# A change to a kernel

A Trainium2 kernel in Tile for eight cores. Each change is traced through the code before it is run; then its result is given, and at the end why.

## The inputs

From the reference program:

~~~python
kernel_name = 'mk_seq_postln_d1_jaxref_r4_233e1b'
_drawn_inputs = setup_float32
def setup_float32(seed: int=0):
    np.random.seed(seed)
    _w = jnp.asarray
    def _L0_attn_setup():
        import jax, jax.numpy as jnp
        import numpy as np
        D_MODEL = 512
        HEADS = 16
        HEAD_DIM = D_MODEL // HEADS
        key = jax.random.key(0)
        k1, k2, k3 = jax.random.split(key, 3)
        B, S = (1, 512)
        x = jax.random.normal(k1, (B, S, D_MODEL), dtype=jnp.float32)
        Wqkv_w = jax.random.normal(k2, (D_MODEL + 2 * HEAD_DIM, D_MODEL), dtype=jnp.float32) * D_MODEL ** (-0.5)
        Wqkv_b = jnp.zeros((D_MODEL + 2 * HEAD_DIM,), dtype=jnp.float32)
        out_w = jax.random.normal(k3, (D_MODEL, D_MODEL), dtype=jnp.float32) * D_MODEL ** (-0.5)
        out_b = jnp.zeros((D_MODEL,), dtype=jnp.float32)
        return {'x': x, 'Wqkv_w': Wqkv_w, 'Wqkv_b': Wqkv_b, 'out_w': out_w, 'out_b': out_b}
    _L0_attn_in = _L0_attn_setup()
    def _L0_ffn_setup():
        import jax, jax.numpy as jnp
        import numpy as np
        B, S, D, E, FF, TOPK = (4, 512, 512, 8, 128, 2)
        key = jax.random.key(0)
        k0, k1, k2, k3, k4 = jax.random.split(key, 5)
        x = jax.random.normal(k0, (B, S, D), dtype=jnp.float32)
        router_w = jax.random.normal(k1, (E, D), dtype=jnp.float32) * 0.02
        w1 = jax.random.normal(k2, (E, D, FF), dtype=jnp.float32) * 0.02
        w2 = jax.random.normal(k3, (E, FF, D), dtype=jnp.float32) * 0.02
        w3 = jax.random.normal(k4, (E, D, FF), dtype=jnp.float32) * 0.02
        return {'x': x, 'router_w': router_w, 'w1': w1, 'w2': w2, 'w3': w3}
    _L0_ffn_in = _L0_ffn_setup()
    _d = {'L0_attn_x': _L0_attn_in['x'], 'L0_attn_Wqkv_w': _L0_attn_in['Wqkv_w'], 'L0_attn_Wqkv_b': _L0_attn_in['Wqkv_b'], 'L0_attn_out_w': _L0_attn_in['out_w'], 'L0_attn_out_b': _L0_attn_in['out_b'], 'L0_ffn_router_w': _L0_ffn_in['router_w'], 'L0_ffn_w1': _L0_ffn_in['w1'], 'L0_ffn_w2': _L0_ffn_in['w2'], 'L0_ffn_w3': _L0_ffn_in['w3']}
    _x0 = _d['L0_attn_x']
    _d['L0_attn_x'] = jax.random.normal(jax.random.fold_in(jax.random.key(0), 1), (2, 2048, 512), dtype=_x0.dtype)
    del _x0
    return _d
def setup_float32(seed=0):
    import zlib
    import numpy as np
    out = dict(_drawn_inputs(seed))
    spreads = {'L0_attn_Wqkv_b': (0.0, 0.1), 'L0_attn_out_b': (0.0, 0.1)}
    factors = {'L0_ffn_router_w': 3.723, 'L0_ffn_w1': 3.29, 'L0_ffn_w2': 3.215, 'L0_ffn_w3': 3.214}
    for name, (base, spread) in spreads.items():
        noise = np.random.default_rng([zlib.crc32(name.encode()), seed]).standard_normal(out[name].shape)
        drawn = base * np.exp(spread * noise) if base else spread * noise
        out[name] = jnp.asarray(drawn.astype(out[name].dtype))
    for name, factor in factors.items():
        out[name] = (out[name] * factor).astype(out[name].dtype)
    return out
def setup_inputs():
    return {k: jnp.asarray(v).astype(jnp.bfloat16) for k, v in setup_float32(0).items()}
~~~

## The kernel

This version passes the check below. Parts that the changes do not touch are left out, as marked.

~~~python
from collections import deque
import numpy as np
import ml_dtypes
import concourse.bass as bass
import concourse.tile as tile
from concourse import mybir
from concourse.libnrt import PhysicalAddress, get_dma_mask_from_physical, logical_to_physical_core_id
F32 = mybir.dt.float32
F16 = mybir.dt.float16
BF = mybir.dt.bfloat16
ACTF = mybir.ActivationFunctionType
OP = mybir.AluOpType
SHIFT = 50.0
REC_LO, REC_HI = 1e-33, 1e30
SCALE = 32.0 ** -0.5
NODE_CORES = 128
NWARM = 15
WARM = 1.3
ET = mybir.EngineType
def input_shard_spec():
    return {"L0_attn_x": ("core_a", None, None)}
def _masks():
    m = np.zeros((4, 128, 32), np.float32)
    for c in range(4):
        for d in range(4):
            for p in range(32):
                for q in range(32):
                    ok = p < q or (p == q and (d == 0 or c + d >= 4))
                    m[c, 32 * d + p, q] = 1.0 if ok else 0.0
    return m.astype(ml_dtypes.bfloat16)
def _score_masks():
    i = np.arange(128)
    m = np.zeros((4, 128, 4, 128), np.float32)
    for c in range(4):
        for d in range(4):
            ok = i[None, :] <= i[:, None] if d == 0 or c + d >= 4 else i[None, :] < i[:, None]
            m[c, :, d, :] = np.where(ok, 0.0, -1e30)
    return m.reshape(4, 128, 512).astype(ml_dtypes.bfloat16)
def kernel(tc, ins, outs):
# ... lines 40 to 45 left out
    PSUM = bass.MemoryType.PSUM
    mask_dram = nc.inline_tensor(_masks(), name="diag_masks")
    smask_dram = nc.inline_tensor(_score_masks(), name="score_masks")
    slow_dram = nc.dram_tensor("slow_out", [8, 128, 2048], BF)
    id16_dram = nc.inline_tensor(np.eye(128, dtype=np.float16), name="ident16")
    idb_dram = nc.inline_tensor(np.eye(128).astype(ml_dtypes.bfloat16), name="identb")
    iota_dram = nc.inline_tensor(np.tile(np.arange(8, dtype=np.float32), (128, 1)), name="iota8")
    with (
        tc.tile_pool(name="const", bufs=1) as cp,
        tc.tile_pool(name="work", bufs=2) as wp,
        tc.tile_pool(name="moe", bufs=3) as mp,
        tc.tile_pool(name="probs", bufs=8) as pp,
        tc.tile_pool(name="psS", bufs=3, space=PSUM) as psS,
        tc.tile_pool(name="psA", bufs=1, space=PSUM) as psA,
        tc.tile_pool(name="psM", bufs=1, space=PSUM) as psM,
    ):
        def const(shape, dt, name):
            return cp.tile(shape, dt, name=name)
# ... lines 64 to 73 left out
        ) as cc:
# ... lines 75 to 84 left out
            bq = const([128, 4], BF, "bq")
            mask = const([128, 32], BF, "mask")
            obb = const([128, 512], BF, "obb")
            own = const([128, 4, 512], BF, "own")
# ... lines 89 to 95 left out
            nc.scalar.dma_start(ident16[:], id16_dram[:, :])
            nc.scalar.dma_start(bkv[:], bqkv[512:576].unsqueeze(0).broadcast_to([128, 64]))
            wq_v = wqkv[0:512, :].rearrange("(g p) d -> p g d", p=128)
            with tc.manual_schedule(engines={ET.SP}):
# ... lines 100 to 104 left out
                nc.sync.dma_start(wqn[:, 2:4], wq_v[:, 2:4])
                nc.sync.dma_start(mask[:], mask_dram[bass.ds(c_sp, 1)].rearrange("o p q -> (o p) q"))
            warm = const([128, 256], BF, "warm")
            eps = const([128, 1], F32, "eps")
            nc.gpsimd.memset(eps[:], 1e-5)
            mhalf = const([128, 1], F32, "mhalf")
            nc.gpsimd.memset(mhalf[:], -0.5)
            onesc = const([128, 1], BF, "onesc")
            nc.gpsimd.memset(onesc[:], 1.0)
            ones1 = const([1, 128], BF, "ones1")
            nc.gpsimd.memset(ones1[:], 1.0)
            Vx = const([128, 4, 4, 33], F16, "Vx")
            nc.gpsimd.memset(Vx[:], 1.0)
            VM = const([128, 16, 33], F16, "VM")
            nc.gpsimd.memset(VM[:], 1.0)
            Pd = {}
            for m in range(1, 4):
                for a in range(6):
                    t = const([128, 2, 2, 128], BF, f"Pd{m}_{a}")
                    nc.gpsimd.memset(t[:, :, :, 0:32 * m], 0.0)
                    Pd[m, a] = t
            def sbank(dt=F32):
                n = 512 if dt == F32 else 1024
                return psS.tile([128, 2, n], dt, name="S", tag="S")
            deferred = []
            nextq = []
            scales = []
            def run_scales(k):
                for f in scales[:k]:
                    scales.remove(f)
                    f()
            def flush():
                for f in deferred[:]:
                    deferred.remove(f)
                    f()
            def run_next():
                for f in nextq[:]:
                    nextq.remove(f)
                    f()
            def run_all():
                while deferred or nextq or scales:
                    run_scales(9)
                    flush()
                    run_next()
            def mtile(dt=F32):
                return psM.tile([128, 512 if dt == F32 else 1024], dt, name="M", tag="M")[:]
            accb = psA.tile([128, 512], F32, name="accb")
            cols = [0.0]
            def mm(o, lhsT, rhs, **kw):
                cols[0] += int(np.prod(o.shape[1:])) * lhsT.shape[0] / 128
                nc.tensor.matmul(o, lhsT=lhsT, rhs=rhs, **kw)
            def tp(o, i, ident):
                cols[0] += int(np.prod(o.shape[1:]))
                nc.tensor.transpose(o, i, ident)
            def keep_warm(n, o=None):
                for _ in range(n):
                    mm(accb[:, 264:512] if o is None else o[:, 0:248], lhsT=warm[:, 0:128], rhs=warm[:, 0:248], start=False, stop=True, skip_group_check=True)
            man = tc.manual_schedule(engines={ET.PE, ET.Activation, ET.DVE})
            man.__enter__()
            nc.vector.memset(warm[:], 0.25)
            own_slot = [None] + [nc.vector.snap((pid_v // 4) * 4 + (pid_v + dl) % 4) for dl in range(1, 4)]
            early = const([128, 1], BF, "early")
            nc.vector.tensor_copy(early[:], warm[:, bass.ds(own_slot[1], 1)])
            mm(accb[:], lhsT=warm[:, 0:128], rhs=warm[:].unsqueeze(1).broadcast_to([128, 2, 256]), start=True, stop=True, skip_group_check=True)
            keep_warm(NWARM)
            xT = const([128, 4, 512], BF, "xT")
            wkvT = const([128, 4, 64], BF, "wkvT")
            wqT = const([128, 4, 512], BF, "wqT")
            ps = mtile(BF)
            for k in range(4):
                tp(ps[:, k * 64:(k + 1) * 64], wkvn[:, k * 128:(k + 1) * 128], identb[0:64, 0:64])
            nc.vector.tensor_copy(wkvT[:].rearrange("p k e -> p (k e)"), ps[:, 0:256])
            keep_warm(4)
            def halves(dst, src, g):
                if g % 2 == 0:
                    nc.scalar.copy(dst, src)
                else:
                    nc.vector.tensor_copy(dst, src)
            for j in range(4):
# ... lines 184 to 186 left out
                halves(xT[:, :, j * 128:(j + 1) * 128], ps.rearrange("p (k t) -> p k t", k=4), j)
                keep_warm(2 if j == 1 else 0)
            def wq_t(g, ps):
                for k in range(4):
                    tp(ps[:, k * 128:(k + 1) * 128], wqn[:, g, k * 128:(k + 1) * 128], identb[:])
                halves(wqT[:, :, g * 128:(g + 1) * 128], ps[:, 0:512].rearrange("p (k e) -> p k e", k=4), int(g == 1))
            wq_t(0, sbank(BF)[:, 0])
            wq_t(1, sbank(BF)[:, 0])
            pskv = mtile()
            for j in range(4):
                for k in range(4):
                    mm(pskv[:, j * 64:(j + 1) * 64], lhsT=xT[:, k, j * 128:(j + 1) * 128], rhs=wkvT[:, k, :],
                       start=(k == 0), stop=(k == 3), skip_group_check=True)
            nc.vector.tensor_tensor(
                kvn[:].rearrange("p (j e) -> p j e", j=4), pskv[:, 0:256].rearrange("p (j e) -> p j e", j=4),
                bkv[:].unsqueeze(1).broadcast_to([128, 4, 64]), op=OP.add)
            with tc.high_priority():
                cc.remote_dma_broadcast_einops(kvall[:], kvn[:], remote_sem=cc.sems[0], repeat="R p f -> S p R f")
            cc.wait_inc(cc.sems[0], 16, acquire=[kvall[:]])
            KT = const([128, 4, 512], F16, "KT")
            KM = const([128, 16, 128], F16, "KM")
            QT = const([128, 4, 512], F16, "QT")
# ... lines 209 to 212 left out
            def repeat_k(dl, kv):
                kvr = kv.rearrange("p (j e) -> p j e", j=4)
                nc.vector.tensor_copy(kr[:, dl], kvr[:, :, 0:32].unsqueeze(2).broadcast_to([128, 4, 4, 32]))
                nc.gpsimd.tensor_copy(Vx[:, dl, :, 0:32], kvr[:, :, 32:64])
            def build_k(dl, pst):
                for j in range(4):
                    mm(pst[:, j * 128:(j + 1) * 128], lhsT=kr[:, dl, j].rearrange("p r e -> p (r e)"),
                       rhs=ident16[:], start=True, stop=True, skip_group_check=True)
                inst = nc.vector.tensor_copy(KT[:, dl, :], pst)
                km[dl] = nc.gpsimd.tensor_copy(KM[:, :, 32 * dl:32 * dl + 32], KT[:, dl, :].rearrange("p (b i) -> p b i", i=32))
                return inst
# ... lines 224 to 226 left out
            keep_warm(2)
            def q_proj(s, g0, g1, ps):
                for g in range(g0, g1):
                    for k in range(4):
                        mm(ps[:, g * 128:(g + 1) * 128], lhsT=wqT[:, k, g * 128:(g + 1) * 128], rhs=xT[:, k, 128 * s:128 * s + 128],
                           start=(k == 0), stop=(k == 3), skip_group_check=True)
                nc.vector.tensor_tensor(
                    QT[:, g0:g1, 128 * s:128 * s + 128], ps[:, g0 * 128:g1 * 128].rearrange("p (g t) -> p g t", t=128),
                    bqf[:, g0:g1].unsqueeze(2).broadcast_to([128, g1 - g0, 128]), op=OP.add)
            kt0 = build_k(0, mtile())
            q_proj(2, 0, 2, sbank()[:, 0])
            q_proj(3, 0, 2, sbank()[:, 0])
            kvm = const([128, 3, 256], F16, "kvm")
            arrived = []
            def remote_kv():
                for dl in range(1, 4):
                    arrived.append(nc.vector.tensor_copy(kvm[:, dl - 1, :].unsqueeze(1), kvall[:, bass.ds(own_slot[dl], 1), :]))
                    repeat_k(dl, kvm[:, dl - 1, :])
            xb = const([128, 4, 512], F32, "xb")
            xb16 = const([128, 512], F16, "xb16")
            def early_loads():
                with tc.manual_schedule(engines={ET.SP}):
                    d = nc.sync.dma_start(own[:], ow[:, :].rearrange("(k p) e -> p k e", p=128))
                    tc.add_manual_dep(d.ins, kt0.ins.name, mybir.DependencyInfo(mybir.DependencyClass.Sync, mybir.DependencyReason.DATA), reason="after the K/V exchange starts")
                    nc.sync.dma_start(rwn[:], rw[:, :])
                    nc.sync.dma_start(obb[:], ob[0:512].unsqueeze(0).broadcast_to([128, 512]))
                    nc.sync.dma_start(iota8[:], iota_dram[:, :])
                    nc.sync.dma_start(w1s[:], w1[:, :, :].rearrange("e (p k) f -> p e k f", k=4))
            def late_loads():
                with tc.manual_schedule(engines={ET.SP}):
                    d = nc.sync.dma_start(w3s[:], w3[:, :, :].rearrange("e (p k) f -> p e k f", k=4))
                    tc.add_manual_dep(d.ins, arrived[0].ins.name, mybir.DependencyInfo(mybir.DependencyClass.Sync, mybir.DependencyReason.DATA), reason="after the K/V exchange")
                    nc.sync.dma_start(w2s[:], w2[:, :, :].rearrange("e p d -> p e d"))
            def build_vm(ps):
                for dl in range(4):
                    for m in range(4):
                        mm(ps[32 * dl:32 * dl + 32, 128 * m:128 * m + 128], lhsT=ident16[:, 32 * m:32 * m + 32], rhs=Vx[:, dl, :, 0:32],
                           start=True, stop=True, skip_group_check=True)
                nc.vector.tensor_copy(VM[:, :, 0:32].rearrange("p (j m) e -> p m j e", m=4), ps.rearrange("p (m j e) -> p m j e", m=4, j=4))
            owT = const([128, 4, 512], BF, "owT")
            rwT = const([128, 4, 8], BF, "rwT")
            def prep_ow(g):
                def f():
                    ps = ctile(BF)
                    for k in range(4):
                        tp(ps[:, k * 128:(k + 1) * 128], own[:, k, g * 128:(g + 1) * 128], identb[:])
                    with tc.high_priority():
                        nc.vector.tensor_copy(owT[:, g, :], ps[:, 0:512])
                return f
            def prep_rw():
                ps = ctile(BF)
                for k in range(4):
                    tp(ps[:, k * 8:(k + 1) * 8], rwn[:, bass.ds(k, 128, 4)], identb[0:8, 0:8])
                nc.vector.tensor_copy(rwT[:].rearrange("p k e -> p (k e)"), ps[:, 0:32])
            steps = []
            done = {}
            second = []
            now = [0]
            def add_bg(slot, new):
                for name, kind, deps, fn in new:
                    steps.append(((slot, name), kind, [((slot, d), g) for d, g in deps], fn, now[0]))
            def run_bg(kind):
                for st in sorted(steps, key=lambda st: st[0][1] != "oproj"):
                    name, k, deps, fn, born = st
                    if k in kind and now[0] > born and all(d in done and now[0] - done[d] >= g for d, g in deps):
                        steps.remove(st)
                        done[name] = now[0]
                        print("bg", now[0], name)
                        fn()
                        return True
                return False
            def ctile(dt=F32):
                return sbank(dt)[:, 0]
            rec = const([128, 4, 16], F32, "rec")
            ctx = const([128, 4, 512], F16, "ctx")
            osb = const([128, 4, 512], BF, "osb")
            out_v = out.rearrange("b (s p c) d -> b s p c d", s=4, p=128, c=4)
            def rstd(mv):
                rs = wp.tile([128, 1], F32, name="rs")
                nc.vector.tensor_scalar(rs[:], mv[:, 1:2], 1e-5, None, op0=OP.add)
                rs2 = wp.tile([128, 1], F32, name="rs2")
                nc.gpsimd.tensor_tensor(rs2[:], rs[:], mhalf[:], op=OP.pow)
                return rs2
            def normalize(dst, src, stats, then=None):
                mv = wp.tile([128, 2], F32, name="mv")
                nc.vector.bn_aggr(mv[:], stats[:])
                rs2 = rstd(mv)
                def scale():
                    nc.vector.tensor_scalar(dst, src, mv[:, 0:1], rs2[:], op0=OP.subtract, op1=OP.mult)
                    if then:
                        then()
                scales.append(scale)
            def ctx_t(st, s, hh, ps):
                for g in (2 * hh, 2 * hh + 1):
                    tp(ps[:, g * 128:(g + 1) * 128], ctx[:, s, g * 128:(g + 1) * 128], ident16[:])
            def router_mm(st, ps):
                for k in range(4):
                    mm(ps[:, 0:8], lhsT=st["x1T"][:, k, :], rhs=rwT[:, k, :], start=(k == 0), stop=(k == 3))
            def router_copy(ps):
                sc = wp.tile([128, 8], F32, name="sc")
                nc.vector.tensor_copy(sc[:], ps[:, 0:8])
                return sc
            def router_top2(st, sc, eng):
                m8 = wp.tile([128, 8], F32, name="m8")
                nc.vector.max(m8[:], sc[:])
                ix = wp.tile([128, 8], mybir.dt.uint32, name="ix")
                nc.vector.max_index(ix[:], m8[:], sc[:])
                d = wp.tile([128, 1], F32, name="d")
                eng.tensor_tensor(d[:], m8[:, 1:2], m8[:, 0:1], op=OP.subtract)
                ixf = wp.tile([128, 2], F32, name="ixf")
                eng.tensor_copy(ixf[:], ix[:, 0:2])
                st["h"] = wp.tile([128, 8, 128], BF, name="h")
                def weigh():
                    e = wp.tile([128, 1], F32, name="e")
                    nc.scalar.activation(e[:], d[:], ACTF.Exp)
                    den = wp.tile([128, 1], F32, name="den")
                    eng.tensor_scalar(den[:], e[:], 2.0, 2.0, op0=OP.mult, op1=OP.add)
                    def gates():
                        p1 = wp.tile([128, 1], F32, name="p1")
                        nc.vector.reciprocal(p1[:], den[:])
                        p2 = wp.tile([128, 1], F32, name="p2")
                        eng.tensor_tensor(p2[:], p1[:], e[:], op=OP.mult)
                        g1 = wp.tile([128, 8], F32, name="g1")
                        eng.tensor_scalar(g1[:], iota8[:], ixf[:, 0:1], p1[:], op0=OP.is_equal, op1=OP.mult)
                        g2 = wp.tile([128, 8], F32, name="g2")
                        eng.tensor_scalar(g2[:], iota8[:], ixf[:, 1:2], p2[:], op0=OP.is_equal, op1=OP.mult)
                        st["G"] = wp.tile([128, 8], F16, name="G")
                        eng.tensor_tensor(st["G"][:], g1[:], g2[:], op=OP.add)
                    nextq.append(gates)
                deferred.append(weigh)
            def up_mm(st, ws, es, ps):
                for i, e in enumerate(es):
                    for k in range(4):
                        mm(ps[:, i * 128:(i + 1) * 128], lhsT=ws[:, e, k, :], rhs=st["x1T"][:, k, :],
                           start=(k == 0), stop=(k == 3), skip_group_check=True)
            def gate_tp(st, es, ps):
                for i, e in enumerate(es):
                    tp(ps[:, i * 128:(i + 1) * 128], st["G"][:, e:e + 1].broadcast_to([128, 128]), ident16[:])
            def silu_u(src):
                u = mp.tile([128, 512], BF, name="u")
                def tanh():
                    th = wp.tile([128, 512], F32, name="th")
                    nc.scalar.activation(th[:], src, ACTF.Tanh, scale=0.5)
                    nextq.append(lambda: nc.vector.scalar_tensor_tensor(u[:], th[:], 1.0, src, op0=OP.add, op1=OP.mult))
                deferred.append(tanh)
                return u
            def h_out(st, es):
                return st["h"][:, es[0]:es[-1] + 1, :].rearrange("p e t -> p (e t)")
            def down_mm(st, es, ps, hf, start):
                for e in es:
                    mm(ps, lhsT=st["h"][:, e, :], rhs=w2s[:, e, hf * 256:hf * 256 + 256], start=(start and e == es[0]), stop=True, skip_group_check=True)
            def half(hf):
                return slice(hf * 256, hf * 256 + 256)
            def post_steps(s, send=None):
                st = {}
                def s_ctx():
                    ps = ctile(F16)
                    ctx_t(st, s, 0, ps)
                    ctx_t(st, s, 1, ps)
                    st["ctxT"] = wp.tile([128, 4, 128], F16, name="ctxT")
                    with tc.high_priority():
                        nc.vector.tensor_copy(st["ctxT"][:].rearrange("p g q -> p (g q)"), ps[:, 0:512])
                def residual(ps, name, res, dst, then=None):
                    y = wp.tile([128, 512], F32, name=name)
                    with tc.high_priority():
                        nc.vector.tensor_tensor(y[:], ps, res, op=OP.add)
                    stats = wp.tile([128, 1, 6], F32, name="stats")
                    nc.vector.bn_stats(stats[:, 0, :], y[:])
                    normalize(dst, y[:], stats, then)
                def s_oproj():
                    ps = mtile()
                    for g in range(4):
                        mm(ps, lhsT=st["ctxT"][:, g, :], rhs=owT[:, g, :], start=(g == 0), stop=(g == 3))
                    st["x1"] = wp.tile([128, 512], F16, name="x1")
                    residual(ps, "y", xb[:, s, :], st["x1"][:])
                def s_x1t():
                    ps = ctile(F16)
                    for k in range(4):
                        tp(ps[:, k * 128:(k + 1) * 128], st["x1"][:, bass.ds(k, 128, 4)], ident16[:])
                    st["x1T"] = wp.tile([128, 4, 128], F16, name="x1T")
                    with tc.high_priority():
                        nc.vector.tensor_copy(st["x1T"][:].rearrange("p k q -> p (k q)"), ps[:, 0:512])
                def s_router():
                    ps = ctile()
                    router_mm(st, ps)
                    with tc.high_priority():
                        sc = router_copy(ps)
                    router_top2(st, sc, nc.gpsimd)
                def s_up1(eh):
                    def f():
                        ps = mtile()
                        up_mm(st, w1s, range(4 * eh, 4 * eh + 4), ps)
                        x = mp.tile([128, 512], BF, name="xup")
                        with tc.high_priority():
                            nc.vector.tensor_copy(x[:], ps)
                        st["u", eh] = silu_u(x[:])
                    return f
                def s_up3(eh):
                    def f():
                        ps = mtile()
                        up_mm(st, w3s, range(4 * eh, 4 * eh + 4), ps)
                        st["v", eh] = mp.tile([128, 512], BF, name="v")
                        with tc.high_priority():
                            nc.vector.tensor_tensor(st["v", eh][:], st["u", eh][:], ps, op=OP.mult)
                    return f
                def s_gate():
                    ps = mtile(F16)
                    gate_tp(st, range(8), ps)
                    for eh in range(2):
                        nc.vector.tensor_tensor(h_out(st, range(4 * eh, 4 * eh + 4)), st["v", eh][:], ps[:, eh * 512:(eh + 1) * 512], op=OP.mult)
                def s_down0():
                    st["ps"] = mtile()
                    for e in range(4):
                        mm(st["ps"], lhsT=st["h"][:, e, :], rhs=w2s[:, e, :], start=(e == 0), stop=True, skip_group_check=True)
                    second.append(s_down1)
                def s_down1():
                    for e in range(4, 8):
                        mm(st["ps"], lhsT=st["h"][:, e, :], rhs=w2s[:, e, :], start=False, stop=True, skip_group_check=True)
                    residual(st["ps"], "y2", st["x1"][:], osb[:, s, :], (lambda: send(s)) if send else None)
                return [("ctx", "C", [], s_ctx), ("oproj", "M", [("ctx", 1)], s_oproj), ("x1t", "C", [("oproj", 3)], s_x1t),
                        ("router", "C", [("x1t", 1)], s_router), ("up1a", "M", [("x1t", 1)], s_up1(0)), ("up1b", "M", [("up1a", 1)], s_up1(1)),
                        ("up3a", "M", [("up1a", 2)], s_up3(0)), ("up3b", "M", [("up1b", 2), ("up3a", 1)], s_up3(1)),
                        ("gate", "M", [("router", 3), ("up3b", 1)], s_gate), ("down", "M", [("gate", 1)], s_down0)]
            def flag_send():
                ge = wp.tile([128, 64], F32, name="ge")
                r = rec[:].rearrange("p s h -> p (s h)")
                nc.gpsimd.tensor_scalar(ge[:], r, REC_LO, None, op0=OP.is_ge)
                le = wp.tile([128, 64], F32, name="le")
                nc.gpsimd.tensor_scalar(le[:], r, REC_HI, None, op0=OP.is_le)
                nc.gpsimd.tensor_tensor(good[:], ge[:], le[:], op=OP.mult)
                cc.remote_dma_broadcast_einops(goods[:], good[:], remote_sem=cc.sems[5], repeat="R p f -> S p R f")
                cc.wait_inc(cc.sems[5], 16, acquire=[goods[:]])
            def flag_sum():
                ps = sbank()[:, 0]
                mm(ps[0:1, :], lhsT=onesc[:], rhs=goods[:].rearrange("p r f -> p (r f)"), start=True, stop=True)
                low = wp.tile([1, 1], F32, name="low")
                nc.vector.tensor_reduce(low[:], ps[0:1, :], axis=mybir.AxisListType.X, op=OP.min)
                nc.vector.tensor_scalar(unsafe[:], low[:], 127.5, None, op0=OP.is_lt)
            tst = {}
            def tail_ctx0():
                ps = ctile(F16)
                ctx_t(tst, 3, 0, ps)
                tst["ctxT"] = wp.tile([128, 4, 128], F16, name="ctxT")
                nc.vector.tensor_copy(tst["ctxT"][:, 0:2].rearrange("p g q -> p (g q)"), ps[:, 0:256])
            def tail_pre():
                tst["o"] = [sbank()[:, 0, 0:256], mtile()[:, 0:256]]
                for hf, o in enumerate(tst["o"]):
                    mm(o, lhsT=ident16[:], rhs=xb16[:, half(hf)], start=True, stop=True, skip_group_check=True)
                    for g in range(2):
                        mm(o, lhsT=tst["ctxT"][:, g, :], rhs=owT[:, g, half(hf)], start=False, stop=True, skip_group_check=True)
            def normalize_halves(dst, o):
                stats = wp.tile([128, 2, 6], F32, name="stats2")
                for hf in range(2):
                    nc.vector.bn_stats(stats[:, hf, :], o[hf])
                mv = wp.tile([128, 2], F32, name="mv")
                nc.vector.bn_aggr(mv[:], stats[:])
                rs = rstd(mv)
                nmr = wp.tile([128, 1], F32, name="nmr")
                nc.vector.scalar_tensor_tensor(nmr[:], mv[:, 0:1], -1.0, rs[:], op0=OP.mult, op1=OP.mult)
                nc.scalar.activation(dst[:, half(1)], o[1], ACTF.Identity, bias=nmr[:], scale=rs[:])
                nc.vector.tensor_scalar(dst[:, half(0)], o[0], mv[:, 0:1], rs[:], op0=OP.subtract, op1=OP.mult)
            def tail():
                st = tst
# ... lines 490 to 493 left out
                for hf in range(2):
                    for g in (2, 3):
                        mm(st["o"][hf], lhsT=st["ctxT"][:, g, :], rhs=owT[:, g, half(hf)], start=False, stop=True, skip_group_check=True)
                keep_warm(17)
                st["x1"] = wp.tile([128, 512], F16, name="x1")
                normalize_halves(st["x1"], st["o"])
                st["x1T"] = wp.tile([128, 4, 128], F16, name="x1T")
# ... lines 501 to 533 left out
            def send(s):
                for arm in tc.SwitchCoreId([mybir.EngineType.Pool, mybir.EngineType.SP], n=NODE_CORES):
                    me = arm.logical % 8
                    dst = PhysicalAddress.from_phys(logical_to_physical_core_id(arm.logical - me), node_id=arm.node_id_4)
                    total = 0
                    for r in range(1, 8):
                        total += bin(get_dma_mask_from_physical(logical_to_physical_core_id(arm.logical - me + r), dst.phys)).count("1")
                    if me:
                        cc.remote_dma(recv[s][:, me, :], osb[:, s, :], remote_sem=cc.sems[1 + s], pid=dst.pnc, routing_id=dst.rid,
                                      dma_engine_mask=get_dma_mask_from_physical(arm.pa.phys, dst.phys))
                    else:
                        cc.wait_entry_barrier(synchronizes=[])
                        cc.wait_inc(cc.sems[1 + s], total, acquire=[recv[s][:]])
                        nc.sync.dma_start(out_v[0, s, :, 0, :], osb[:, s, :])
                        nc.sync.dma_start(out_v[0, s, :, 1:4, :], recv[s][:, 1:4, :])
                        nc.sync.dma_start(out_v[1, s, :, :, :], recv[s][:, 4:8, :])
            def width(kb):
                return 128 - 32 * kb[2] if kb[0] == "d" else 128
            def segment(s, hh, kbs, part, merge):
                gl, cur, off = [], [], 0
                for kb in kbs:
                    if off + 2 * width(kb) > 512:
                        gl.append(cur)
                        cur, off = [], 0
                    cur.append(kb)
                    off += 2 * width(kb)
                gl.append(cur)
                return [dict(s=s, hh=hh, kbs=g, first=i == 0, last=i == len(gl) - 1, part=part, merge=merge) for i, g in enumerate(gl)]
            parts = {(2, 0): [("f", 0, 0), ("f", 1, 0)], (2, 1): [("f", 0, 0), ("f", 1, 0)], (3, 0): [("f", 0, 0), ("f", 1, 0)],
                     (1, 0): [("f", 0, dl) for dl in range(4)]}
            part_no = {p: i for i, p in enumerate(parts)}
            seq = []
            for (s, hh), kbs in parts.items():
                seq += segment(s, hh, kbs, True, False)
            for s in (0, 1, 2, 3):
                for hh in range(2):
                    f = [("f", j, dl) for dl in range(4) for j in range(s)]
                    f = [kb for kb in f if kb not in parts.get((s, hh), [])]
                    d = [("d", s, m) for m in range(4)]
                    kbs = d[:2] + f[:1] + d[2:] + f[1:] if s >= 2 else f + d
                    seq += segment(s, hh, kbs, False, (s, hh) in parts)
            pacc = const([128, 4, 264], F32, "pacc")
            def kT_ap(kb, r):
                if kb[0] == "f":
                    return KT[32 * r:32 * r + 32, kb[2], 128 * kb[1]:128 * kb[1] + 128]
                return KM[32 * r:32 * r + 32, 4 * kb[1] + kb[2], :]
            def scores(u, warm_n=0, negmax=None):
                s, hh = u["s"], u["hh"]
                tiles = [sbank(), sbank()]
                for _ in range(warm_n):
                    mm(tiles[0][:, 0, 0:256], lhsT=warm[:, 0:128], rhs=warm[:], start=True, stop=True, skip_group_check=True)
                off = 0
                for kb in u["kbs"]:
                    w = width(kb)
                    for r2 in range(2):
                        for ch in range(2):
                            r = 2 * ch + r2
                            mm(tiles[ch][:, r2, off:off + 2 * w], lhsT=kT_ap(kb, r),
                                             rhs=QT[32 * r:32 * r + 32, 2 * hh:2 * hh + 2, 128 * s + 128 - w:128 * s + 128],
                                             start=True, stop=True, skip_group_check=True)
                            if negmax:
                                mm(tiles[ch][:, r2, off:off + 2 * w], lhsT=negmax[0][32 * r:32 * r + 1, :],
                                   rhs=negmax[1][32 * r:32 * r + 1, 2 * hh:2 * hh + 2, 128 * s + 128 - w:128 * s + 128],
                                   start=False, stop=True, skip_group_check=True)
                    off += 2 * w
                return tiles
            cnt = {}
            def exps(u, tile_, shift=SHIFT):
                kbs, res, off = u["kbs"], [], 0
                nf = 0
                while nf < len(kbs) and kbs[nf][0] == "f":
                    nf += 1
                if nf:
                    P = pp.tile([128, 2, nf, 2, 128], BF, name=f"P{nf}", tag="P")
                    nc.scalar.activation(P[:].rearrange("p r k g q -> p r (k g q)"), tile_[:, :, 0:256 * nf], ACTF.Exp, bias=-shift, scale=SCALE)
                    res = [P[:, :, i] for i in range(nf)]
                    off = 256 * nf
                for kb in kbs[nf:]:
                    w, m = width(kb), kb[2]
                    if m == 0:
                        P = pp.tile([128, 2, 2, 128], BF, name="Pm0", tag="P")
                    else:
                        n = cnt.get(m, 0)
                        cnt[m] = n + 1
                        P = Pd[m, n % 6]
                    src = tile_[:, :, off:off + 2 * w].rearrange("p r (g q) -> p r g q", g=2)
                    nc.scalar.activation(P[:, :, :, 128 - w:128], src, ACTF.Exp, bias=-shift, scale=SCALE)
                    nc.gpsimd.tensor_tensor(P[:, :, :, 32 * m:32 * m + 32], P[:, :, :, 32 * m:32 * m + 32],
                                            mask[:].unsqueeze(1).unsqueeze(1).broadcast_to([128, 2, 2, 32]), op=OP.mult)
                    off += 2 * w
                    res.append(P[:])
                return res
            def av(u, ch, P, slow=False):
                acc = accb[:, 0:264].rearrange("p (h e) -> p h e", h=8)
                for i, kb in enumerate(u["kbs"]):
                    v = Vx[:, kb[2], kb[1], :] if kb[0] == "f" else VM[:, 4 * kb[1] + kb[2], :]
                    for r2 in range(2):
                        for g in range(2):
                            h = 4 * g + 2 * ch + r2
                            mm(acc[:, h, :], lhsT=P[i][:, r2, g, :], rhs=v,
                                             start=(u["first"] and i == 0 and ch == 0 and r2 == 0 and g == 0),
                                             stop=True, skip_group_check=True)
                if not (u["last"] and ch == 1):
                    return
                s, hh = u["s"], u["hh"]
                if u["part"]:
                    with tc.high_priority():
                        nc.vector.tensor_copy(pacc[:, part_no[s, hh], :], accb[:, 0:264])
                    return
                src = acc
                if u["merge"]:
                    src = wp.tile([128, 8, 33], F32, name="accs")
# ... lines 646 to 649 left out
                nc.vector.tensor_tensor(ctx[:, s, 256 * hh:256 * hh + 256].rearrange("p (h d) -> p h d", h=8),
                                        src[:, :, 0:32], rc.unsqueeze(2).broadcast_to([128, 8, 32]), op=OP.mult)
                if slow:
                    return
                if hh == 1 and s != 3:
                    add_bg(s, post_steps(s, send))
                if hh == 0 and s == 3:
                    add_bg(3, [("ctx", "C", [], tail_ctx0)])
            cols[0], need = 0, 2500
            tiles = scores(seq[0])
            late = {0: [remote_kv, lambda: q_proj(1, 0, 2, mtile())], 1: [lambda: build_k(2, mtile())], 2: [lambda: q_proj(0, 0, 2, mtile())],
                    3: [lambda: build_vm(mtile())], 4: [lambda: q_proj(0, 2, 4, mtile())], 6: [lambda: q_proj(1, 2, 4, mtile())],
                    8: [lambda: q_proj(3, 2, 4, mtile())]}
            soon = {1: [lambda: build_k(1, mtile())], 2: [lambda: build_k(3, mtile())]}
            early_loads()
            def act_time(n):
                kbs = seq[min(n, len(seq) - 1)]["kbs"]
                return 0.06 * (len(kbs) - (kbs[0][0] == kbs[-1][0] == "f")) + 0.42 * sum(width(kb) for kb in kbs) / 128
            def long_enough(n):
                return act_time(n) + 2 * act_time(n + 1) > 0.5
            prev = None
            for n, u in enumerate(seq):
                run_next()
                P0 = exps(u, tiles[0])
                P1 = exps(u, tiles[1])
                flush()
                if n == 0:
                    q_proj(2, 2, 4, mtile())
                if n + 1 < len(seq):
                    tiles = scores(seq[n + 1])
                    for f in soon.get(n, []):
                        f()
                if prev:
                    av(prev[0], 0, prev[1])
                    av(prev[0], 1, prev[2])
                for f in late.get(n, []):
                    f()
                if n == 4:
                    late_loads()
                    add_bg(9, [(f"ow{g}", "C", [], prep_ow(g)) for g in range(4)] + [("rw", "C", [], prep_rw)])
                if 4 <= n < 8:
                    j = n - 4
                    nc.vector.tensor_tensor(xb[:, j, :] if j < 3 else xb16[:], xt[:, j, :], obb[:], op=OP.add)
                old = len(scales)
                if second:
                    second.pop()()
                elif long_enough(n):
                    run_bg("M")
                if long_enough(n):
                    run_bg("C")
                if n < len(seq) - 2:
                    run_scales(old)
                    short = max(0, int(np.ceil((need - cols[0]) / 248)))
                    keep_warm(short, mtile() if short and prev and prev[0]["last"] and not second else None)
                    need = max(need, cols[0] - 600) + max(2300, WARM * sum(4 * 2 * width(kb) / 1.2 for kb in seq[n + 1]["kbs"]))
                now[0] += 1
                prev = (u, P0, P1)
            def fill():
                now[0] += 9
                run_all()
                if second:
                    second.pop()()
                else:
                    run_bg("MC")
            print("left", [x[0] for x in steps], len(seq))
            while steps or second:
                fill()
            tail_pre()
# ... lines 718 to 721 left out
            tail()
            assert not steps
            man.__exit__(None, None, None)
            def slow_path():
                smask = pp.tile([128, 512], BF, name="smask", tag="P")
                nc.sync.dma_start(smask[:], smask_dram[bass.ds(c_sp, 1)].rearrange("o p q -> (o p) q"))
                onesk = warm[:, 0:128]
                nc.vector.memset(onesk, 1.0)
                negm = xt[:]
                nc.gpsimd.tensor_tensor(xb[:, 3, :], xt[:, 3, :], obb[:], op=OP.add)
                for s in range(4):
                    mx = wp.tile([128, 16, 3], F32, name="mx")
                    if s == 0:
                        nc.vector.memset(mx[:], -1e30)
                    for h in range(16):
# ... lines 737 to 739 left out
                        for dl in range(4):
                            mm(d[:, 0, 128 * dl:128 * dl + 128], lhsT=q, rhs=KT[32 * r:32 * r + 32, dl, 128 * s:128 * s + 128],
                               start=True, stop=True, skip_group_check=True)
                        dm = pp.tile([128, 512], F32, name="dm", tag="P")
                        nc.vector.tensor_tensor(dm[:], d[:, 0, :], smask[:], op=OP.add)
                        nc.vector.tensor_reduce(mx[:, h, 0:1], dm[:], axis=mybir.AxisListType.X, op=OP.max)
                        for p in range(2 if s else 0):
                            f = sbank()
                            for i in range(2):
# ... lines 749 to 751 left out
                    m1 = wp.tile([128, 16], F32, name="m1")
                    nc.vector.tensor_reduce(m1[:], mx[:], axis=mybir.AxisListType.X, op=OP.max)
                    mw = pp.tile([128, 16, 32], BF, name="mw", tag="P")
# ... lines 755 to 782 left out
~~~

## The check

Each version is built for the chip and then run in the instruction-level simulator with its race detector on. The run must end, and the outputs must be finite and agree with the reference within bounds. A version can fail by a data race, a semaphore race, a deadlock, NaN or inf, wrong values, a read of memory that it has not written, or a refusal by the build. The simulator fills memory that was never written with NaN and refuses most reads of bytes that still belong to an earlier tile. Tile gives a tile its slot at its first write; tiles of one tag take their slots in the order in which the code first writes them, while other ready work may be reordered; a deadlock over slots is found when the kernel is built.

## Change 1, to the kernel above

~~~diff
--- before.py
+++ after.py
@@ -126,6 +126,7 @@
             def sbank(dt=F32):
                 n = 512 if dt == F32 else 1024
                 return psS.tile([128, 2, n], dt, name="S", tag="S")
+            now = [0]
             deferred = []
             nextq = []
             scales = []
@@ -133,10 +134,13 @@
                 for f in scales[:k]:
                     scales.remove(f)
                     f()
-            def flush():
-                for f in deferred[:]:
-                    deferred.remove(f)
-                    f()
+            def defer(f):
+                deferred.append((now[0], f))
+            def flush(age=0):
+                for t, f in deferred[:]:
+                    if now[0] - t >= age:
+                        deferred.remove((t, f))
+                        f()
             def run_next():
                 for f in nextq[:]:
                     nextq.remove(f)
@@ -158,7 +162,7 @@
                 nc.tensor.transpose(o, i, ident)
             def keep_warm(n, o=None):
                 for _ in range(n):
-                    mm(accb[:, 264:512] if o is None else o[:, 0:248], lhsT=warm[:, 0:128], rhs=warm[:, 0:248], start=False, stop=True, skip_group_check=True)
+                    mm(accb[:, 264:512] if o is None else o[:, 0:248], lhsT=warm[:, 0:128], rhs=warm[:, 0:248], start=o is not None, stop=True, skip_group_check=True)
             man = tc.manual_schedule(engines={ET.PE, ET.Activation, ET.DVE})
             man.__enter__()
             nc.vector.memset(warm[:], 0.25)
@@ -281,7 +285,6 @@
             steps = []
             done = {}
             second = []
-            now = [0]
             def add_bg(slot, new):
                 for name, kind, deps, fn in new:
                     steps.append(((slot, name), kind, [((slot, d), g) for d, g in deps], fn, now[0]))
@@ -353,7 +356,7 @@
                         st["G"] = wp.tile([128, 8], F16, name="G")
                         eng.tensor_tensor(st["G"][:], g1[:], g2[:], op=OP.add)
                     nextq.append(gates)
-                deferred.append(weigh)
+                defer(weigh)
             def up_mm(st, ws, es, ps):
                 for i, e in enumerate(es):
                     for k in range(4):
@@ -368,7 +371,7 @@
                     th = wp.tile([128, 512], F32, name="th")
                     nc.scalar.activation(th[:], src, ACTF.Tanh, scale=0.5)
                     nextq.append(lambda: nc.vector.scalar_tensor_tensor(u[:], th[:], 1.0, src, op0=OP.add, op1=OP.mult))
-                deferred.append(tanh)
+                defer(tanh)
                 return u
             def h_out(st, es):
                 return st["h"][:, es[0]:es[-1] + 1, :].rearrange("p e t -> p (e t)")
@@ -445,8 +448,8 @@
                     residual(st["ps"], "y2", st["x1"][:], osb[:, s, :], (lambda: send(s)) if send else None)
                 return [("ctx", "C", [], s_ctx), ("oproj", "M", [("ctx", 1)], s_oproj), ("x1t", "C", [("oproj", 3)], s_x1t),
                         ("router", "C", [("x1t", 1)], s_router), ("up1a", "M", [("x1t", 1)], s_up1(0)), ("up1b", "M", [("up1a", 1)], s_up1(1)),
-                        ("up3a", "M", [("up1a", 2)], s_up3(0)), ("up3b", "M", [("up1b", 2), ("up3a", 1)], s_up3(1)),
-                        ("gate", "M", [("router", 3), ("up3b", 1)], s_gate), ("down", "M", [("gate", 1)], s_down0)]
+                        ("up3a", "M", [("up1a", 3)], s_up3(0)), ("up3b", "M", [("up1b", 3), ("up3a", 1)], s_up3(1)),
+                        ("gate", "M", [("router", 4), ("up3b", 1)], s_gate), ("down", "M", [("gate", 1)], s_down0)]
             def flag_send():
                 ge = wp.tile([128, 64], F32, name="ge")
                 r = rec[:].rearrange("p s h -> p (s h)")
@@ -598,7 +601,7 @@
                     off += 2 * w
                 return tiles
             cnt = {}
-            def exps(u, tile_, shift=SHIFT):
+            def exps(u, tile_, shift=SHIFT, masks=None):
                 kbs, res, off = u["kbs"], [], 0
                 nf = 0
                 while nf < len(kbs) and kbs[nf][0] == "f":
@@ -618,8 +621,12 @@
                         P = Pd[m, n % 6]
                     src = tile_[:, :, off:off + 2 * w].rearrange("p r (g q) -> p r g q", g=2)
                     nc.scalar.activation(P[:, :, :, 128 - w:128], src, ACTF.Exp, bias=-shift, scale=SCALE)
-                    nc.gpsimd.tensor_tensor(P[:, :, :, 32 * m:32 * m + 32], P[:, :, :, 32 * m:32 * m + 32],
-                                            mask[:].unsqueeze(1).unsqueeze(1).broadcast_to([128, 2, 2, 32]), op=OP.mult)
+                    block = P[:, :, :, 32 * m:32 * m + 32]
+                    keep = mask[:].unsqueeze(1).unsqueeze(1).broadcast_to([128, 2, 2, 32])
+                    if masks is None:
+                        nc.gpsimd.tensor_tensor(block, block, keep, op=OP.mult)
+                    else:
+                        masks.append(lambda b=block: nc.vector.tensor_tensor(b, b, keep, op=OP.mult))
                     off += 2 * w
                     res.append(P[:])
                 return res
@@ -657,8 +664,8 @@
                     add_bg(3, [("ctx", "C", [], tail_ctx0)])
             cols[0], need = 0, 2500
             tiles = scores(seq[0])
-            late = {0: [remote_kv, lambda: q_proj(1, 0, 2, mtile())], 1: [lambda: build_k(2, mtile())], 2: [lambda: q_proj(0, 0, 2, mtile())],
-                    3: [lambda: build_vm(mtile())], 4: [lambda: q_proj(0, 2, 4, mtile())], 6: [lambda: q_proj(1, 2, 4, mtile())],
+            late = {0: [remote_kv, lambda: q_proj(1, 0, 2, mtile())], 1: [lambda: build_k(2, mtile())], 3: [lambda: q_proj(0, 0, 2, mtile())],
+                    4: [lambda: build_vm(mtile())], 5: [lambda: q_proj(0, 2, 4, mtile())], 6: [lambda: q_proj(1, 2, 4, mtile())],
                     8: [lambda: q_proj(3, 2, 4, mtile())]}
             soon = {1: [lambda: build_k(1, mtile())], 2: [lambda: build_k(3, mtile())]}
             early_loads()
@@ -666,13 +673,14 @@
                 kbs = seq[min(n, len(seq) - 1)]["kbs"]
                 return 0.06 * (len(kbs) - (kbs[0][0] == kbs[-1][0] == "f")) + 0.42 * sum(width(kb) for kb in kbs) / 128
             def long_enough(n):
-                return act_time(n) + 2 * act_time(n + 1) > 0.5
+                return act_time(n + 1) > 0.6
+            masks = []
             prev = None
             for n, u in enumerate(seq):
                 run_next()
                 P0 = exps(u, tiles[0])
-                P1 = exps(u, tiles[1])
-                flush()
+                flush(2)
+                P1 = exps(u, tiles[1], masks=masks)
                 if n == 0:
                     q_proj(2, 2, 4, mtile())
                 if n + 1 < len(seq):
@@ -695,8 +703,9 @@
                     second.pop()()
                 elif long_enough(n):
                     run_bg("M")
-                if long_enough(n):
-                    run_bg("C")
+                run_bg("C")
+                while masks:
+                    masks.pop(0)()
                 if n < len(seq) - 2:
                     run_scales(old)
                     short = max(0, int(np.ceil((need - cols[0]) / 248)))
~~~

### Trace

1. The diff in order.
 - `now` moves up beside `deferred`.
 - `deferred` now holds `(now[0], f)` pairs, and `flush(age=0)` filters them by age.
 - `keep_warm` uses `start=o is not None`. This touches the accb bank and the single "M" bank.
 - `weigh` and `tanh` go through `defer`.
 - The gaps become up3a 3, up3b 3 and gate 4.
 - `exps` gains `masks`. The second half's diagonal mask moves from Pool to DVE and runs at the end of the iteration.
 - `late` moves `q_proj(0,0,2)` to 3, `build_vm` to 4 and `q_proj(0,2,4)` to 5.
 - `long_enough` now gates only "M" steps, while "C" steps run on every trip.
 - The loop calls `flush(2)` between P0 and P1.

2. Names. `now = [0]` stands above `defer`, `flush` and `add_bg`, so every closure finds it. The printed writers of `deferred` are `weigh` and `tanh`, and both use `defer`. `flush` removes the same `(t, f)` tuple that it iterates over a copy of. Parts of `tail` and `slow_path` are left out; nothing is assumed about them.

3. `keep_warm`. With `o` None, start is False as before, on accb columns 264:512. With `o` an `mtile()`, start=True clears the bits of that bank. Could it wipe a live group? "M" has bufs=1 and the tile is new, and the call asks for it only when `not second`, so the `st["ps"]` left open by `s_down0` is not in that bank. The Trainium skill's PSUM page limits the zero region to the output's own 2 KiB bank in the quadrants written, so accb keeps its bits. The warm product is never read.

4. Units. Two full blocks fill 512 columns, so (2,0), (2,1) and (3,0) give n=0, 1, 2, and (1,0) gives 3, 4. s=0 has [d0,d1],[d2,d3] twice: n=5..8. s=1 is 9..14, s=2 is 15..24, and s=3 is 25..39. That makes 40 units.

5. `late`. Scores for unit 5 (s=0, hh=0) are emitted at n=4, and `q_proj(0, 0, 2)` at n=3. Unit 7 (hh=1) is scored at n=6, and `q_proj(0, 2, 4)` is at n=5. VM is first read by `av` of unit 5 at n=6, and `build_vm` is at n=4. VM's source Vx was filled by `repeat_k` for dl 0 before the loop and by `remote_kv` for dl 1 to 3 at n=0. KM is complete after `build_k(3)` at n=2, before unit 5's scores. Every write precedes its read in code order, so Tile sees the dependency.

6. Masks. Can `av` read P1 unmasked? At trip n, `exps(u, tiles[1], masks=masks)` appends one lambda per diagonal block, and `while masks: masks.pop(0)()` runs in the same trip. `av(prev...)` for that unit comes at n+1. For unit 5 (d0, d1), two lambdas run at n=5 and the matmuls come at n=6. `b=block` binds each block; `keep` is the same mask view throughout one call. At n=39 the drain also runs, since it stands outside the `n < len(seq) - 2` test.
 Reuse of Pd: `Pd[m, n % 6]` is taken twice per unit, so a tile comes back after three units that use it, long after its mask and `av`. The Exp writes only columns `128 - w` onward, so the zeros in 0:32m stay.

7. Legality of the DVE mask. Both inputs and the output are bf16 SBUF operands starting at partition 0, with free dims (2, 2, 32). The broadcast operand has zero steps in the first two. All start in the same quadrant, so the Vector page's hang condition on two SBUF inputs in different quadrants does not arise. Input and output are the same access pattern, so no partial overlap exists. No data race follows: Tile orders the DVE mask after the Activation write and before the PE read.

8. `flush(2)`. Is `u` or `G` read before it exists? Take up1a at trip t: tanh is deferred with age t, is emitted at t+2 inside the trip, and its `scalar_tensor_tensor` runs in `run_next` at t+3. up3a's gap of 3 admits it at t+3 at the earliest, after `run_next`. up1b/up3b is the same. For the router at t, `weigh` is at t+2 and `gates` at t+3; `gate` waits for 4. `st["h"]` is set in `router_top2` at t. Every gap covers its writer.

9. Background, by hand. ow0..3 and rw are born at 4 and run at n=5..9. Slot 0 is added at 9, ctx runs at 10, oproj at 11; its scale is emitted at 12, x1t at 14, router and up1a at 15, up1b at 16. At n=18 `act_time(19)` is 0.42 for a lone [f], so M is blocked; up3a is at 19, up3b at 20, gate at 21, down at 22 and the second half at 23. owT was complete by 8 and rwT by 9, both before oproj and router.

10. The "M" slot. Between down at 22 and `second.pop()` at 23, does anything take an `mtile`? `late` ends at 8, `soon` at 2, `run_bg("M")` is the `elif` of `second`, and `keep_warm` is guarded. "C" steps, now ungated, use `ctile` from "S". The single slot cannot be demanded ahead of its reader.

11. The "S" slots, three. Scores take two, and a C step takes the third and drains it by a DVE copy at once. C steps come once per trip, as they could before. The next scores reuse banks whose `exps` are already emitted. The DVE mask waits for Activation's P1, which waits for scores issued earlier; no backward edge appears.

12. Longer lives in mp (bufs=3) and wp (bufs=2). Slot 0's xup tiles are read by 19, its u tiles by 20, and its v tiles by 21. Slot 1 starts oproj at 17, but up1a only at 24, so the fourth xup, u and v are written after the first ones' readers. x1 of slots 0 and 1 occupy two buffers; slot 2's comes after oproj at 27, past slot 0's last read at 23. `mv` and `rs2` are consumed one trip later. No slot cycle.

13. The end. Slot 2's up1a is near 34 and up3a near 37; `act_time` for the last [f] blocks M at 38 and 39. `fill` adds 9 to `now` and calls `run_all`, whose `flush()` has age 0, so pending pairs drain before up3b, gate and down. The `while deferred or nextq or scales` loop ends.

14. Weighing. No semaphore or remote transfer changes, and SBUF and PSUM allocations do not grow. The riskiest new access is the postponed DVE mask on P1, closed by `masks.pop(0)()` in the trip before `av` reads it; next is the delayed `gates`, closed by `("router", 4)`. What remains uncertain is the unprinted tail and slow path. The forecast is a pass.

Verdict before the run: it passes the check (chance of passing: 88 in 100).

### Result

The version passed the check.

## Why change 1 passed

A near version read memory that it had not written, or went out of bounds:

~~~text
concourse.bass_interp.WorkerFailure: Worker process crashed during simulation: 1 (exit code 1), 2 (exit code 1), 3 (exit code 1), 4 (exit code 1), 5 (exit code 1), 6 (exit code 1), 7 (exit code 1), 8 (exit code 1)
Worker 1 raised RuntimeError: Attempt to read data for psum tensor M_547 (id: 32) accessed memory that's potentially conflicting with
- M_537 (line 154, id: 31)
(The other workers' errors are in this exception's `raised`, and on stderr.)
~~~

From that version to this one:

~~~diff
--- before.py
+++ after.py
@@ -163,5 +163,5 @@
             def keep_warm(n, o=None):
                 for _ in range(n):
-                    mm(accb[:, 264:512] if o is None else o[:, 0:248], lhsT=warm[:, 0:128], rhs=warm[:, 0:248], start=False, stop=True, skip_group_check=True)
+                    mm(accb[:, 264:512] if o is None else o[:, 0:248], lhsT=warm[:, 0:128], rhs=warm[:, 0:248], start=o is not None, stop=True, skip_group_check=True)
             man = tc.manual_schedule(engines={ET.PE, ET.Activation, ET.DVE})
             man.__enter__()
~~~

The risk is the warm-up matmul on a fresh "M" tile. Moving `q_proj(0, 0, 2)` from trip 2 to trip 3 leaves trip 2 short. By count, `cols[0]` is 6688 against `need` 7100, so two warm matmuls are added, on an `mtile()` whose columns 0:248 `build_k(3)` left with clear bits. With `build_vm` moved on to trip 4, trip 3 then reaches 9248 against 9400, so `short` is 1. There `prev[0]["last"]` holds, and `keep_warm` takes an `mtile()` right after that `q_proj`.

The last start=True group of that `q_proj` clears the bank's bits and leaves columns 128:256 set. This is the PSUM page's rule: a matmul without `first_mm` adds where the bit is set. With `start=False`, a write to columns 0:248 therefore reads the earlier tile's sums in 128:248. The near version's message reports such a read: M_547 conflicting with M_537. The message does not name the matmul, but only the warm matmuls on an `mtile()` differ between the two versions, and by this count trip 3 holds the first one that finds an earlier tile's bits set. `start=o is not None` makes every warm matmul on its own tile overwrite. On accb, `start` stays False, so the sums in columns 0:264 keep their bits.

The kernel before the change had `start=False` too. There trips 2 and 3 count 7712 against 7100 and 10800 against 9412, so `short` is 0 at both. Its later trips are not counted here.

On a chip. No chip run of this version is shown, and a pass in the simulator leaves that open.

The trace in hindsight. Step 3 decided the near risk only in part. It showed that the new `start` clears no live group's bits, but it never asked what `start=False` would read from the previous "M" tile, and `short` was never computed for trips 2 and 3. Step 5 lists the moved `q_proj(0, 0, 2)` and `build_vm` without linking them to `keep_warm`. Steps 6, 8 and 10 close the postponed masks, the gaps and the single "M" slot soundly. The pass settles, for the simulator, the doubt of step 14 about the unprinted `tail` and slow path only as far as the run took them.

To carry over. When work moves between trips of a loop whose filler count depends on it, recount the filler and check that no start=False matmul on a new PSUM tile finds written-bits that an earlier tile left set in the columns it covers.
